# GNN node-update pipeline: rescheduling the layer-norm tail and the first u1 product across the Scalar, Vector and Tensor engines

A Trainium2 kernel in raw Bass, reviewed for correctness before it was run.

## The reference

~~~python
import numpy as np
import jax
import jax.numpy as jnp
def _softmax(x, axis=-1):
    return jax.nn.softmax(x, axis=axis)
def _gelu(x):
    return jax.nn.gelu(x, approximate=True)
def _silu(x):
    return jax.nn.silu(x)
def _sigmoid(x):
    return jax.nn.sigmoid(x)
def _layernorm(x, axis=-1, eps=1e-05):
    m = jnp.mean(x, axis=axis, keepdims=True)
    v = jnp.var(x, axis=axis, keepdims=True)
    return (x - m) / jnp.sqrt(v + eps)
def _scatter_add(tgt, idx, src, axis=0):
    return tgt.at[idx].add(src)
def _segment_sum(src, seg, n):
    return jax.ops.segment_sum(src, seg, n)
kernel_name = 'mk_gnn_resnorm_d1_gnn_r8_cabb2d'
def setup_inputs(seed: int=0):
    np.random.seed(seed)
    _w = jnp.asarray
    def _rec_inputs():
        import jax
        import jax.numpy as jnp
        _gk = jax.random.key(seed)
        x = -0.0005121 + 1.001 * jax.random.normal(jax.random.fold_in(_gk, 1), (6250, 160), jnp.float32)
        _s = jax.random.randint(jax.random.fold_in(_gk, 2), (100000,), 0, 6250, jnp.int32)
        _d = jax.random.randint(jax.random.fold_in(_gk, 3), (100000,), 0, 6250, jnp.int32)
        _loop = jnp.arange(6250, dtype=jnp.int32)
        src = jnp.concatenate([_s, _d, _loop])
        dst = jnp.concatenate([_d, _s, _loop])
        _o = jnp.argsort(dst, stable=True)
        src = src[_o]
        dst = dst[_o]
        edge_attr_4 = 0.000735704 + 1.0001 * jax.random.normal(jax.random.fold_in(_gk, 11), (206250, 4), jnp.float32)
        node_vec1 = -0.00719938 + 0.999885 * jax.random.normal(jax.random.fold_in(_gk, 13), (6250, 1), jnp.float32)
        return (x, src, dst, edge_attr_4, node_vec1)
    x, src, dst, edge_attr_4, node_vec1 = _rec_inputs()
    def _L0_gnn_setup():
        import jax, jax.numpy as jnp
        import numpy as np
        N = 2500
        E = 80000
        INV_SQRT3 = 0.5773502691896258
        INV8 = 0.125
        INV_SQRT32 = 0.17677669529663687
        INV64 = 0.015625
        INV32 = 0.03125
        INV_SQRT2048 = 0.022097086912079608
        key = jax.random.key(seed)
        ks = jax.random.split(key, 16)
        f32 = jnp.float32
        return {'node_features': jax.random.normal(ks[0], (N, 160), f32), 'edge_index': jax.random.randint(ks[1], (2, E), 0, N), 'edge_attr_tensor': jax.random.normal(ks[2], (E, 4), f32), 'node_attr_scalar_raw': jax.random.normal(ks[3], (N, 1), f32), 'Wm_ss': jax.random.normal(ks[4], (64, 64), f32), 'Wm_vv': jax.random.normal(ks[5], (32, 64), f32), 'Wm_sv': jax.random.normal(ks[6], (64, 32), f32), 'Wm_vs': jax.random.normal(ks[7], (32, 32), f32), 'Lm_s': jax.random.normal(ks[8], (64, 64), f32), 'Lm_v': jax.random.normal(ks[9], (32, 32), f32), 'Wu_ss': jax.random.normal(ks[10], (64, 64, 64), f32), 'Wu_vv': jax.random.normal(ks[11], (32, 32, 64), f32), 'Wu_sv': jax.random.normal(ks[12], (64, 32, 32), f32), 'Wu_vs': jax.random.normal(ks[13], (32, 64, 32), f32), 'Lu_s': jax.random.normal(ks[14], (64, 64), f32), 'Lu_v': jax.random.normal(ks[15], (32, 32), f32)}
    _L0_gnn_all = _L0_gnn_setup()
    _L0_gnn_in = {k: v for k, v in _L0_gnn_all.items() if k in ('Wm_ss', 'Wm_vv', 'Wm_sv', 'Wm_vs', 'Lm_s', 'Lm_v', 'Wu_ss', 'Wu_vv', 'Wu_sv', 'Wu_vs', 'Lu_s', 'Lu_v')}
    del _L0_gnn_all
    return {'x': x, 'src': src, 'dst': dst, 'edge_attr_4': edge_attr_4, 'node_vec1': node_vec1, 'L0_gnn_Wm_ss': _L0_gnn_in['Wm_ss'], 'L0_gnn_Wm_vv': _L0_gnn_in['Wm_vv'], 'L0_gnn_Wm_sv': _L0_gnn_in['Wm_sv'], 'L0_gnn_Wm_vs': _L0_gnn_in['Wm_vs'], 'L0_gnn_Lm_s': _L0_gnn_in['Lm_s'], 'L0_gnn_Lm_v': _L0_gnn_in['Lm_v'], 'L0_gnn_Wu_ss': _L0_gnn_in['Wu_ss'], 'L0_gnn_Wu_vv': _L0_gnn_in['Wu_vv'], 'L0_gnn_Wu_sv': _L0_gnn_in['Wu_sv'], 'L0_gnn_Wu_vs': _L0_gnn_in['Wu_vs'], 'L0_gnn_Lu_s': _L0_gnn_in['Lu_s'], 'L0_gnn_Lu_v': _L0_gnn_in['Lu_v']}
def reference(x, src, dst, edge_attr_4, node_vec1, L0_gnn_Wm_ss, L0_gnn_Wm_vv, L0_gnn_Wm_sv, L0_gnn_Wm_vs, L0_gnn_Lm_s, L0_gnn_Lm_v, L0_gnn_Wu_ss, L0_gnn_Wu_vv, L0_gnn_Wu_sv, L0_gnn_Wu_vs, L0_gnn_Lu_s, L0_gnn_Lu_v):
    import jax
    import jax.numpy as jnp
    def _L0_gnn_ref(node_features, edge_index, edge_attr_tensor, node_attr_scalar_raw, Wm_ss, Wm_vv, Wm_sv, Wm_vs, Lm_s, Lm_v, Wu_ss, Wu_vv, Wu_sv, Wu_vs, Lu_s, Lu_v):
        import jax, jax.numpy as jnp
        import numpy as np
        N = 2500
        E = 80000
        INV_SQRT3 = 0.5773502691896258
        INV8 = 0.125
        INV_SQRT32 = 0.17677669529663687
        INV64 = 0.015625
        INV32 = 0.03125
        INV_SQRT2048 = 0.022097086912079608
        n = node_features.shape[0]
        e = edge_attr_tensor.shape[0]
        row, col = (edge_index[0], edge_index[1])
        r_vec = edge_attr_tensor[:, :3]
        dist = edge_attr_tensor[:, 3:4]
        xj = node_features[col]
        s = xj[:, :64]
        v = xj[:, 64:].reshape(e, 32, 3)
        m0 = s @ Wm_ss * dist * INV8 + jnp.einsum('eui,ei->eu', v, r_vec) @ Wm_vv * (INV_SQRT3 * INV_SQRT32)
        m1 = (s @ Wm_sv)[:, :, None] * r_vec[:, None, :] * INV8 + jnp.einsum('eui,uw->ewi', v, Wm_vs) * dist[:, :, None] * INV_SQRT32
        m0 = m0 + s @ Lm_s * INV8
        m1 = m1 + jnp.einsum('eui,uw->ewi', v, Lm_v) * INV_SQRT32
        msg = jnp.concatenate([m0, m1.reshape(e, 96)], axis=-1)
        agg = jax.ops.segment_sum(msg, row, num_segments=n)
        a0 = agg[:, :64]
        a1 = agg[:, 64:].reshape(n, 32, 3)
        xs = node_features[:, :64]
        xv = node_features[:, 64:].reshape(n, 32, 3)
        u0 = jnp.einsum('nu,nv,uvw->nw', xs, a0, Wu_ss) * INV64 + jnp.einsum('nui,nvi,uvw->nw', xv, a1, Wu_vv) * (INV_SQRT3 * INV32)
        u1 = jnp.einsum('nu,nvi,uvw->nwi', xs, a1, Wu_sv) * INV_SQRT2048 + jnp.einsum('nui,nv,uvw->nwi', xv, a0, Wu_vs) * INV_SQRT2048
        u0 = u0 + xs @ Lu_s * INV8
        u1 = u1 + jnp.einsum('nui,uw->nwi', xv, Lu_v) * INV_SQRT32
        upd = jnp.concatenate([u0, u1.reshape(n, 96)], axis=-1)
        return node_features + upd
    edge_index = jnp.stack([src, dst])
    x = _layernorm(x + _L0_gnn_ref(x, edge_index, edge_attr_4, node_vec1, L0_gnn_Wm_ss, L0_gnn_Wm_vv, L0_gnn_Wm_sv, L0_gnn_Wm_vs, L0_gnn_Lm_s, L0_gnn_Lm_v, L0_gnn_Wu_ss, L0_gnn_Wu_vv, L0_gnn_Wu_sv, L0_gnn_Wu_vs, L0_gnn_Lu_s, L0_gnn_Lu_v), axis=-1)
    return x
_drawn_inputs = setup_inputs
def setup_inputs(seed=0):
    import zlib
    import numpy as np
    out = dict(_drawn_inputs(seed))
    spreads = {}
    factors = {}
    for name, (base, spread) in spreads.items():
        noise = np.random.default_rng([zlib.crc32(name.encode()), seed]).standard_normal(out[name].shape)
        drawn = base * np.exp(spread * noise) if base else spread * noise
        out[name] = jnp.asarray(drawn.astype(out[name].dtype))
    for name, factor in factors.items():
        out[name] = (out[name] * factor).astype(out[name].dtype)
    return out
~~~

## The kernel before

This version passed the check below.

Parts that the change does not touch are left out, as marked.

~~~python
from contextlib import ExitStack
import concourse.bass as bass
from concourse import mybir
P = 128
LANE = 4
HALF = LANE // 2
SUPER = P * HALF
SHIFT = SUPER.bit_length() - 1
BITS = P.bit_length() - 1
STEP = 13
FIRST_STEPS = (5, 12)
CHUNK_STEPS = 27
REC = 6
RING = 4
S, V = 64, 32
D = S + 3 * V
SR, VR = 2 * D, 2 * D + 3 * S
SUMS = VR + V
SUMS_A = SUMS // 2
BANK = 512
ZSS, ZU = S * S // BANK, V * V // BANK
PAIRS = ZSS // 2
SRING = URING = 2
PAIR_AT = (0, 1, 2, 1)
PRODS = 4
REGION = 17752
EPS = 1e-5
INV_SQRT3, INV8, INV_SQRT32 = 0.5773502691896258, 0.125, 0.17677669529663687
INV64, INV32, INV_SQRT2048 = 0.015625, 0.03125, 0.022097086912079608
ALU = mybir.AluOpType
ACT = mybir.ActivationFunctionType
F32, BF16 = mybir.dt.float32, mybir.dt.bfloat16
I32, U32, U16 = mybir.dt.int32, mybir.dt.uint32, mybir.dt.uint16
AX_X = mybir.AxisListType.X
# ... lines 35 to 40 left out
def gnn_kernel(nc, x, src, dst, attr, node_vec, Wm_ss, Wm_vv, Wm_sv, Wm_vs, Lm_s, Lm_v,
               Wu_ss, Wu_vv, Wu_sv, Wu_vs, Lu_s, Lu_v, out):
    N, E = x.shape[0], src.shape[0]
    NB = -(-N // P)
    NK = NB + 1 + (NB + 1) % 2
    NU = NB + NB % 2
    NTAIL = N - (NB - 1) * P
    STEPS = -(-(-(-E // P)) // STEP)
    STEPS += STEPS % 2
    COLS = STEPS * STEP
    CHUNK = CHUNK_STEPS * STEP
# ... lines 52 to 56 left out
    FULL = E // COLS
    REST = E - FULL * COLS
    assert FULL == P - 1 and 0 < REST < COLS and NB < NU <= NK
    GROUPS = -(-(P * COLS // SUPER + NK) // (2 * RING)) * 2 * RING
    BATCHES = GROUPS // 2
    assert GROUPS % 2 == 0 and GROUPS // 2 <= BANK and NB <= BATCHES // RING
    SLOTS = GROUPS * SUPER
    table = nc.dram_tensor("edge_table", (SLOTS, REC), F32, kind="Internal").ap()
    batches_of_table = table.rearrange("(q h p j) w -> q p h (j w)", h=2, p=P, j=HALF)
    ctx = ExitStack()
    with ctx:
        def sb(name, shape, dt=F32):
            return ctx.enter_context(nc.sbuf_tensor(name, shape, dt))
        def sem(name):
            return ctx.enter_context(nc.semaphore(name))
        xall = sb("xall", [P, NU, D])
        sums = sb("sums", [P, NK, SUMS])
        residual = xall[:, NB, :]
# ... lines 75 to 103 left out
        FILL = SLOTS // P // 16
# ... lines 105 to 114 left out
        first_group = carve([NK])
        before = carve([NK])
        ones_mat = carve([P])
        lower = carve([P])
# ... lines 119 to 129 left out
        WEIGHTS = S * S // 2 + V * V + V * V // P * S + 4 * D + 3 * V
        AT_WEIGHTS = REGION - GROUPS - WEIGHTS
# ... lines 132 to 163 left out
        psum = ctx.enter_context(nc.psum_tensor("psum", [P, 8, BANK], F32))
# ... lines 165 to 221 left out
        CONSTS = 11
# ... lines 223 to 240 left out
        WLOADS = len(list(weight_loads()))
        @block.sync
        def _(sp):
# ... lines 244 to 279 left out
            with sp.Fori(NB, BATCHES // RING) as i:
                load_records(i)
            pairs = NU // 2
            with sp.Fori(0, pairs - 1) as i:
                sp.wait_ge(s_done, 2 * i + 3)
                sp.dma_start(out[ds(i * 2 * P, 2 * P), :].rearrange("(b p) d -> p b d", p=P),
                             xall[:, ds(i * 2, 2), :]).then_inc(s_store, 16)
            sp.wait_ge(s_done, NU + 1)
            stores = pairs - 1
            for b in range(NU - 2, NB):
                n = min(P, N - b * P)
                sp.dma_start(out[b * P:b * P + n, :], xall[0:n, b, :]).then_inc(s_store, 16)
# ... lines 292 to 294 left out
        def _(pool):
            g = nc.gpsimd
            g.iota(iota[:, :], [[1, P]], base=0, channel_multiplier=0, allow_small_or_imprecise_dtypes=True).then_inc(s_const, 1)
            g.iota(bucket_no, [[1, NK]], base=0, channel_multiplier=0, allow_small_or_imprecise_dtypes=True).then_inc(s_const, 1)
            g.iota(group_no, [[1, GROUPS]], base=0, channel_multiplier=0, allow_small_or_imprecise_dtypes=True).then_inc(s_const, 1)
            g.memset(ones_mat, 1.0).then_inc(s_const, 1)
            g.memset(ones_row, 1.0).then_inc(s_const, 1)
# ... lines 302 to 323 left out
            with pool.Fori(0, BATCHES // RING) as i:
                for r in range(RING):
                    pool.wait_ge(s_rec[r], i * 16 + 16)
                    pool.sem_inc(s_passed, 1)
                    for j in range(LANE):
                        g.indirect_dma_start(
                            out=feat[r][:, j, 0:D], out_offset=None, in_=x,
                            in_offset=bass.IndirectOffsetOnAxis(ap=rec[r][:, j, 4:5].bitcast(U32), axis=0)).then_inc(s_xg[r], 16)
            with pool.Fori(0, NU // 2) as i:
                for p in range(2):
                    xv = blk_x[p][:, S:D].rearrange("p (u i) -> p u i", i=3)
# ... lines 335 to 354 left out
                                g.tensor_tensor(pair[0], pair[0], pair[1], ALU.add).then_inc(s_tree, 1)
                            add_pair(2 * c - 2)
                            pool.wait_ge(s_g, b * 5 + 2 * c)
                            g.tensor_tensor(gm, gm, gt, ALU.add).then_inc(s_g, 1)
                    add_pair(3)
        @block.scalar
        def _(act):
            a = nc.scalar
            act.wait_ge(s_attr, 32)
            act.wait_ge(s_edges, 64)
            def stage(i):
                for h in range(2):
                    cols = ds(i * 2 * STEP + h * STEP, STEP)
                    act.wait_ge(s_slots, i * 2 + h + 1)
                    if type(i) is not int:
                        act.wait_ge(s_scattered[h], i * 16 * STEP)
                    a.activation(stage_rec[h][:, :, 0:4], attr_s[:, cols, :], ACT.Copy)
                    a.activation(stage_rec[h][:, :, 4].bitcast(I32), col_i[:, cols], ACT.Copy)
                    a.activation(stage_rec[h][:, :, 5], row_i[:, cols], ACT.Copy)
                    a.activation(stage_slot[h], slot[:, cols], ACT.Copy).then_inc(s_staged, 1)
            stage(0)
            with act.Fori(1, STEPS // 2) as i:
                stage(i)
            act.wait_ge(s_raw, 32)
            act.wait_ge(s_w, 1)
            a.activation(w_u1.rearrange("p (w v) -> p w v", v=V), raw_u1.rearrange("p (v w) -> p w v", w=V), ACT.Copy,
                         scale=INV_SQRT2048).then_inc(s_turned, 1)
            def times_dist(i):
                for r in range(RING):
                    act.wait_ge(s_xg[r], i * 16 * LANE + 16 * LANE)
                    for j in range(LANE):
                        last = a.activation(feat[r][:, j, D:2 * D], feat[r][:, j, 0:D], ACT.Copy, scale=rec[r][:, j, 3:4])
                    last.then_inc(s_xd, 1)
            with act.Fori(0, BATCHES // RING // 2) as i:
                times_dist(i)
            act.wait_ge(s_wload, 16 * WLOADS)
            a.activation(w_ss, w_ss, ACT.Copy, scale=INV64)
            a.activation(w_vv, w_vv, ACT.Copy, scale=INV_SQRT3 * INV32)
            a.activation(w_sv01, w_sv01, ACT.Copy, scale=INV8)
            a.activation(w_sv2[0:S, :], w_sv2[0:S, :], ACT.Copy, scale=INV8)
            a.activation(w_sv2[S:S + V, :], w_sv2[S:S + V, :], ACT.Copy, scale=INV_SQRT3 * INV_SQRT32)
            for w in (w_lm, w_wm, w_lin):
                a.activation(w[0:S, 0:S], w[0:S, 0:S], ACT.Copy, scale=INV8)
                last = a.activation(w[0:3 * V, S:D], w[0:3 * V, S:D], ACT.Copy, scale=INV_SQRT32)
            last.then_inc(s_wready, 1)
            with act.Fori(BATCHES // RING // 2, BATCHES // RING) as i:
                times_dist(i)
            act.wait_ge(s_added, GROUPS + 2 * RING)
            act.wait_ge(s_x, 16 * NB)
            for h in range(2):
                for z in (xs_low[h][S:P, :], xs_high[h][0:S, :], a0_t[h][0:S, :]):
                    a.activation(z, ident[0:S, :], ACT.Copy, scale=0.0)
            def multiply(b, p, *banks):
                for n in banks:
                    act.wait_ge(s_pair, b * PAIRS + n // 2 + 1)
                    act.wait_ge(s_zs, b * ZSS + n + 1)
                    for k in range(BANK // S):
                        at = n * (BANK // S) + k
                        last = a.activation(prod_ss[n % PRODS][:, k * S:(k + 1) * S], psum[:, n % SRING, k * S:(k + 1) * S], ACT.Copy,
                                            scale=agg[p][:, at:at + 1])
                    last.then_inc(s_sfree, 1)
            def stage_block(b, p):
                if not (type(b) is int and b == 0):
                    act.wait_ge(s_t, b)
                a.activation(blk_sum, sums[:, ds(b, 1), :].rearrange("p o c -> p (o c)"), ACT.Copy)
                if not (type(b) is int and b == 0):
                    act.wait_ge(s_main, b)
                a.activation(blk_x[p], xall[:, ds(b, 1), :].rearrange("p o c -> p (o c)"), ACT.Copy).then_inc(s_blk, 1)
            def copy_turned(b, p):
                act.wait_ge(s_t, b + 1)
                a.activation(xs_low[p][0:S, :], psum[0:S, 5, 3 * P:BANK], ACT.Copy)
                a.activation(xs_high[p][S:P, :], psum[0:S, 5, 3 * P:BANK], ACT.Copy)
                a.activation(flip[:, 0:P], psum[:, 5, 2 * P:3 * P], ACT.Copy)
                a.activation(flip[0:S, P:3 * P], psum[0:S, 5, 0:2 * P], ACT.Copy)
                a.activation(flip[0:3 * V, 3 * P:6 * P], psum[0:3 * V, 4, 0:3 * P], ACT.Copy)
                a.activation(xv_t[p][0:3 * V, :], psum[0:3 * V, 4, 3 * P:BANK], ACT.Copy).then_inc(s_tt, 1)
            def copy_messages(b, p):
                act.wait_ge(s_ag, b + 1)
                if not (type(b) is int and b == 0):
                    act.wait_ge(s_sfree, (b - 1) * ZSS + SRING)
                a.activation(agg[p], psum[:, 6, 0:D], ACT.Copy).then_inc(s_agc, 1)
            def copy_a0(b, p):
                act.wait_ge(s_a0, b + 1)
                a.activation(a0_t[p][S:P, :], psum[0:S, 6, D:D + P], ACT.Copy).then_inc(s_a0c, 1)
            def gram_copies(b):
                for h in range(2):
                    act.wait_ge(s_gt, b * 2 + h + 2)
                    a.activation(gram_t[h], psum[:, 4 + h, :], ACT.Copy).then_inc(s_gtc, 1)
            def deviation(b):
                act.wait_ge(s_var, b + 1)
                a.activation(std, moments[:, 1:2], ACT.Sqrt).then_inc(s_std, 1)
            def block_(b, p, before=True, after=True):
                act.wait_ge(s_agc, b + 1)
                multiply(b, p, 0, 1)
                if before:
                    gram_copies(b - 1)
                multiply(b, p, 2)
                if after:
                    stage_block(b + 1, 1 - p)
                multiply(b, p, 3, 4)
                if after:
                    copy_turned(b + 1, 1 - p)
                multiply(b, p, 5)
                if after:
                    copy_messages(b + 1, 1 - p)
                if before:
                    deviation(b - 1)
                multiply(b, p, 6)
                if after:
                    copy_a0(b + 1, 1 - p)
                multiply(b, p, 7)
            stage_block(0, 0)
            copy_turned(0, 0)
            copy_messages(0, 0)
            copy_a0(0, 0)
            block_(0, 0, False)
            block_(1, 1)
            with act.Fori(1, NU // 2 - 1) as i:
                block_(i * 2, 0)
                block_(i * 2 + 1, 1)
            block_(NU - 2, 0)
            block_(NU - 1, 1, after=False)
            gram_copies(NU - 1)
            deviation(NU - 1)
        @block.vector
        def _(dve):
            v = nc.vector
            for t, w in ((row_i, NB * P), (col_i, 0)):
                last = v.memset(t[:, REST:COLS], w)
            v.memset(attr_s[:, REST:COLS, :], 0.0).then_inc(s_pad, 1)
            v.memset(empty, 0.0).then_inc(s_empty, 1)
            dve.wait_ge(s_empty, 1)
            v.memset(empty[:, :, 5], -1.0).then_inc(s_empty, 2)
            dve.wait_ge(s_edges, 64)
            v.tensor_scalar(slot.bitcast(I32), row_i, BITS, None, ALU.arith_shift_right).then_inc(s_v, 1)
            dve.wait_ge(s_v, 1)
            v.tensor_copy(block_b, slot.bitcast(I32)).then_inc(s_v, 1)
            v.tensor_scalar(row_i, row_i, P - 1, None, ALU.bitwise_and).then_inc(s_v, 1)
            dve.wait_ge(s_v, 3)
            dve.wait_ge(s_const, CONSTS)
            with dve.Fori(0, NK // 2) as k:
                for h in range(2):
                    dve.wait_ge(s_count, 2 * k + h + 1)
                    v.tensor_scalar(junk[h], block_b, bucket_no[:, ds(2 * k + h, 1)], 0.0, ALU.is_equal, ALU.add,
                                    accum_out=count[:, ds(2 * k + h, 1)]).then_inc(s_count, 1)
            dve.wait_ge(s_prefix, 1)
            v.tensor_copy(total_i, psum[:, 0, 0:NK]).then_inc(s_v, 1)
            dve.wait_ge(s_v, 4)
            v.tensor_scalar(total_i, total_i, SUPER - 1, None, ALU.add).then_inc(s_v, 1)
            dve.wait_ge(s_v, 5)
            v.tensor_scalar(total_i, total_i, SHIFT, None, ALU.arith_shift_right).then_inc(s_v, 1)
            dve.wait_ge(s_v, 6)
            v.tensor_copy(groups_f, total_i).then_inc(s_v, 1)
            dve.wait_ge(s_v, 7)
            v.tensor_tensor_scan(first_group, ones_mat[:, 0:NK], groups_f, 0.0, ALU.mult, ALU.add).then_inc(s_v, 1)
            dve.wait_ge(s_v, 8)
            v.tensor_tensor(first_group, first_group, groups_f, ALU.subtract).then_inc(s_start, 1)
            dve.wait_ge(s_start, 1)
            v.tensor_scalar(before, psum[:, 0, NK:2 * NK], -1.0, None, ALU.add).then_inc(s_v, 1)
            dve.wait_ge(s_v, 9)
            v.scalar_tensor_tensor(out=before, in0=first_group, scalar=float(SUPER), in1=before,
                                   op0=ALU.mult, op1=ALU.add).then_inc(s_v, 1)
            dve.wait_ge(s_startT, 1)
            v.tensor_copy(first_col[0:NK, :], psum[0:NK, 1, 0:1]).then_inc(s_v, 1)
            dve.wait_ge(s_v, 11)
            v.tensor_scalar(started[0:NK, :], group_no[0:NK, :], first_col[0:NK, 0:1], None, ALU.is_ge).then_inc(s_began, 1)
            dve.wait_ge(s_gb, 1)
            v.tensor_scalar(group_bucket.rearrange("p (h q) -> p h q", h=2), psum[:, 2:4, 0:GROUPS // 2], -1.0, None, ALU.add).then_inc(s_v, 1)
            rows0 = [t.rearrange("p (k c) -> p k c", c=W0 + 1) for t in (first_same, first_keep, first_scan)]
            same0, keep0, scan0 = rows0
            v.memset(first_keep, 1.0).then_inc(s_first, 1)
            v.tensor_tensor(same0[:, :, 1:], spread(block_b[:, 0:W0], 1, NK), spread(bucket_no, 2, W0), ALU.is_equal)
            dve.wait_ge(s_v, 10)
            v.tensor_copy(same0[:, :, 0], before)
            dve.wait_ge(s_first, 1)
            v.memset(keep0[:, :, 0], 0.0).then_inc(s_first, 1)
            dve.wait_ge(s_first, 2)
            v.tensor_tensor_scan(first_scan, first_keep, first_same, 0.0, ALU.mult, ALU.add).then_inc(s_first, 1)
            dve.wait_ge(s_first, 3)
            v.tensor_copy(before, scan0[:, :, W0])
            v.tensor_tensor(same0[:, :, 1:], same0[:, :, 1:], scan0[:, :, 1:], ALU.mult).then_inc(s_first, 1)
            dve.wait_ge(s_first, 4)
            v.tensor_reduce(slot[:, 0:W0], same0[:, :, 1:].rearrange("p k c -> p c k"), AX_X, ALU.add).then_inc(s_first, 1)
            dve.wait_ge(s_first, 5)
            v.engine_nop().then_inc(s_slots, FIRST_STEPS[0])
            for c, (step0, steps) in enumerate(chunks[1:]):
                width = steps * STEP
                cols = slice(step0 * STEP, step0 * STEP + width)
                with dve.Fori(0, NK // 2) as k:
                    n = k * 8 + c * 4 * NK + 1
                    dve.wait_ge(s_scan, n)
                    for h in range(2):
                        v.tensor_scalar(same[h][:, 0:width], block_b[:, cols], bucket_no[:, ds(k * 2 + h, 1)], None, ALU.is_equal).then_inc(s_scan, 1)
                    for h in range(2):
                        dve.wait_ge(s_scan, n + 1 + h)
                        v.tensor_tensor_scan(scan[h][:, 0:width], ones_row[:, 0:width], same[h][:, 0:width], before[:, ds(k * 2 + h, 1)], ALU.mult, ALU.add).then_inc(s_scan, 1)
                    for h in range(2):
                        dve.wait_ge(s_scan, n + 3 + 3 * h)
                        dve.sem_inc(s_passed, 1)
                        v.tensor_copy(before[:, ds(k * 2 + h, 1)], scan[h][:, width - 1:width]).then_inc(s_scan, 1)
                        v.copy_predicated(slot[:, cols], same[h][:, 0:width], scan[h][:, 0:width]).then_inc(s_scan, 1)
                dve.wait_ge(s_scan, (c + 1) * 4 * NK + 1)
                v.engine_nop().then_inc(s_slots, steps)
            v.memset(sums[:, :, :], 0.0).then_inc(s_sums0, 1)
            dve.wait_ge(s_sums0, 1)
            v.engine_nop().then_inc(s_added, 2 * RING)
            for h in range(2):
                dve.wait_ge(s_scattered[h], 16 * STEP * (STEPS // 2))
            for t in (w_lm, w_wm, w_sv01, w_sv2, w_lin):
                last = v.memset(t, 0.0)
            last.then_inc(s_w, 1)
            def batch(i, r, add=lambda h: None):
                x_dist, s_r, v_r = feat[r][:, :, 0:2 * D], feat[r][:, :, SR:VR], feat[r][:, :, VR:SUMS]
                dve.wait_ge(s_xg[r], i * 16 * LANE + 16 * LANE)
                v.tensor_tensor(vprod[r].rearrange("p j (u i) -> p j u i", i=3),
                                x_dist[:, :, S:D].rearrange("p j (u i) -> p j u i", i=3),
                                spread(rec[r][:, :, 0:3], 2, V), ALU.mult).then_inc(s_vp, 1)
                add(0)
                v.tensor_tensor(s_r.rearrange("p j (i u) -> p j i u", u=S), spread(x_dist[:, :, 0:S], 2, 3),
                                spread(rec[r][:, :, 0:3], 3, S), ALU.mult)
                v.tensor_tensor(hot[r], spread(iota[:, :], 1, LANE), spread(rec[r][:, :, 5], 2, P), ALU.is_equal)
                dve.wait_ge(s_vp, i * RING + r + 1)
                v.tensor_reduce(v_r, vprod[r].rearrange("p j (u i) -> p j u i", i=3), AX_X, ALU.add).then_inc(s_xr, 1)
                add(1)
            def add_group(q, r, h):
                bucket = dve.value_load(group_bucket[0:1, ds(2 * q + h, 1)], min_val=0, max_val=NK - 1)
                dve.wait_ge(s_grp, 2 * q + h + 1)
                dve.wait_ge(s_added, 2 * q + h + 2 * RING)
                to = sums[:, ds(bucket, 1), :].rearrange("p o (z c) -> p (o z) c", c=SUMS_A)
                bank = 4 * (r % 2) + 2 * h
                v.tensor_tensor(to, to, psum[:, bank:bank + 2, 0:SUMS_A], ALU.add).then_inc(s_added, 1)
            for r in range(RING):
                if r < 2:
                    batch(0, r)
                else:
                    batch(0, r, lambda h: add_group(r - 2, r - 2, h))
            with dve.Fori(1, BATCHES // RING) as i:
                for r in range(RING):
                    batch(i, r, lambda h: add_group(i * RING + r - 2, (r - 2) % RING, h))
            for q in (BATCHES - 2, BATCHES - 1):
                for h in range(2):
                    add_group(q, q % RING, h)
            dve.wait_ge(s_added, GROUPS + 2 * RING)
            v.engine_nop().then_inc(s_sfree, SRING)
            v.engine_nop().then_inc(s_ufree, URING)
            v.engine_nop().then_inc(s_pair, PRODS // 2)
            v.engine_nop().then_inc(s_tree, 4)
            dve.wait_ge(s_wready, 1)
            v.tensor_tensor(w_lin[0:3 * V, :], w_lin[0:3 * V, :], residual[0:3 * V, :], ALU.add).then_inc(s_wready, 1)
            def add_last_pairs(b):
                dve.wait_ge(s_pair, b * PAIRS + PAIRS + PRODS // 2)
                v.tensor_tensor(pair[2], pair[2], pair[1], ALU.add).then_inc(s_tree, 1)
            def add_halves(b):
                dve.wait_ge(s_tree, b * 4 + 6)
                v.tensor_tensor(pair[0], pair[0], pair[2], ALU.add).then_inc(s_tree, 1)
            def sum_u0(b, p):
                dve.wait_ge(s_tree, b * 4 + 7)
                v.tensor_reduce(rr[p][:, 0:S], pair[0].rearrange("p (v w) -> p w v", w=S), AX_X, ALU.add).then_inc(s_tree, 1)
            def add_terms(b, p):
                dve.wait_ge(s_tree, b * 4 + 8)
                dve.wait_ge(s_u, b + 1)
                v.tensor_tensor(rr[p], psum[:, 7, 0:D], rr[p], ALU.add).then_inc(s_y, 1)
            def norm_stats(b, p):
                dve.wait_ge(s_y, b * 4 + 1)
                v.bn_stats(stats, rr[p]).then_inc(s_y, 1)
            def norm_moments(b):
                dve.wait_ge(s_y, b * 4 + 2)
                dve.sem_inc(s_passed, 1)
                v.bn_aggr(moments, stats).then_inc(s_y, 1)
            def add_eps(b):
                dve.wait_ge(s_y, b * 4 + 3)
                v.tensor_scalar(moments[:, 1:2], moments[:, 1:2], EPS, None, ALU.add).then_inc(s_var, 1)
            def invert_deviation(b):
                dve.wait_ge(s_std, b + 1)
                v.reciprocal(rstd, std).then_inc(s_y, 1)
            def normalize(b, p):
                dve.wait_ge(s_y, b * 4 + 4)
                to = xall[:, ds(b, 1), :].rearrange("p o c -> p (o c)")
                v.tensor_scalar(to[:, 0:S], rr[p][:, 0:S], moments[:, 0:1], rstd, ALU.subtract, ALU.mult)
                v.tensor_scalar(to[:, S:D].rearrange("p (w i) -> p i w", i=3), rr[p][:, S:D].rearrange("p (i w) -> p i w", i=3),
                                moments[:, 0:1], rstd, ALU.subtract, ALU.mult).then_inc(s_done, 1)
            def multiply_u1(b, p, z):
                k = z % 2
                other = blk_x[p][:, S:D].rearrange("p (u i) -> p i u", i=3) if k else \
                    agg[p][:, S:D].rearrange("p (i v) -> p i v", i=3)
                to = prod_u.rearrange("p (i w k) -> p i w k", i=3, k=2 * V)[:, :, :, k * V:(k + 1) * V]
                dve.wait_ge(s_zu, b * 2 * ZU + z + 1)
                for i in range(3):
                    last = v.tensor_tensor(to[:, i], psum[:, 2 + z % URING, :].rearrange("p (w k) -> p w k", k=V),
                                           spread(other[:, i], 1, BANK // V), ALU.mult)
                last.then_inc(s_ufree, 1)
            def reduce_u1(b, p, n, signal):
                rr1 = rr[p][:, S:D].rearrange("p (i w) -> p i w", w=V)
                W1 = BANK // V
                dve.wait_ge(s_ufree, b * 2 * ZU + URING + 2 * n + 2)
                v.tensor_reduce(rr1[:, :, n * W1:(n + 1) * W1], prod_u.rearrange("p (i w k) -> p i w k", i=3, k=2 * V), AX_X,
                                ALU.add).then_inc(signal, 1)
            def block_(b, p, before=True, before2=True):
                c, cp = b - 1, 1 - p
                dve.wait_ge(s_agc, b + 1)
                dve.wait_ge(s_main, b + 1)
                multiply_u1(b, p, 0)
                if before2:
                    normalize(b - 2, p)
                if before:
                    add_last_pairs(c)
                multiply_u1(b, p, 1)
                if before:
                    add_halves(c)
                reduce_u1(b, p, 0, s_red)
                if before:
                    sum_u0(c, cp)
                dve.wait_ge(s_red, b + 1)
                multiply_u1(b, p, 2)
                if before:
                    add_terms(c, cp)
                multiply_u1(b, p, 3)
                if before:
                    norm_stats(c, cp)
                reduce_u1(b, p, 1, s_main)
                if before:
                    norm_moments(c)
                    add_eps(c)
                    invert_deviation(c)
            block_(0, 0, False, False)
            block_(1, 1, True, False)
            with dve.Fori(1, NU // 2) as i:
                block_(i * 2, 0)
                block_(i * 2 + 1, 1)
            normalize(NU - 2, 0)
            dve.wait_ge(s_main, NU + 1)
            add_last_pairs(NU - 1)
            add_halves(NU - 1)
            sum_u0(NU - 1, 1)
            add_terms(NU - 1, 1)
            norm_stats(NU - 1, 1)
            norm_moments(NU - 1)
            add_eps(NU - 1)
            invert_deviation(NU - 1)
            normalize(NU - 1, 1)
        @block.tensor
        def _(pe):
            t = nc.tensor
            pe.wait_ge(s_const, CONSTS)
            pe.wait_ge(s_count, NK + 2)
            t.matmul(psum[:, 0, 0:NK], ones_mat, count, start=True, stop=True)
            t.matmul(psum[:, 0, NK:2 * NK], lower, count, start=True, stop=True).then_inc(s_prefix, 1)
            pe.wait_ge(s_start, 1)
            t.transpose(psum[0:NK, 1, 0:P], first_group, ident[:, :]).then_inc(s_startT, 1)
            pe.wait_ge(s_began, 1)
            for h in range(2):
                last = t.matmul(psum[:, 2 + h, 0:GROUPS // 2], ones_mat[0:NK, :],
                                started[0:NK, h * GROUPS // 2:(h + 1) * GROUPS // 2], start=True, stop=True)
            last.then_inc(s_gb, 1)
            with pe.Fori(0, BATCHES // RING) as i:
                for r in range(RING):
                    q = i * RING + r
                    pe.wait_ge(s_xr, q + 1)
                    pe.wait_ge(s_xd, q + 1)
                    for h in range(2):
                        pe.wait_ge(s_added, 2 * q + h + 2 * RING - 3)
                        for z in range(2):
                            for j in range(HALF):
                                last = t.matmul(psum[:, 4 * (r % 2) + 2 * h + z, 0:SUMS_A], hot[r][:, h * HALF + j, :],
                                                feat[r][:, h * HALF + j, z * SUMS_A:(z + 1) * SUMS_A],
                                                start=(j == 0), stop=(j == HALF - 1), skip_group_check=True)
                        last.then_inc(s_grp, 1)
            pe.wait_ge(s_wready, 2)
            pe.wait_ge(s_added, GROUPS + 2 * RING)
            weight_of = [(w_sv01, S, D), (w_lm[:, 0:S], 0, S), (w_wm[:, 0:S], 0, S), (w_lm[:, S:D], S, D), (w_wm[:, S:D], S, D), (w_sv2, 0, D)]
            turned = [(P, 2 * D, 5, 2 * P, 0), (S, 0, 5, 0, P), (S, D, 5, P, 2 * P), (3 * V, S, 4, 0, 3 * P),
                      (3 * V, D + S, 4, P, 4 * P), (3 * V, 2 * D + 2 * S, 4, 2 * P, 5 * P)]
            def turn(b, p):
                pe.wait_ge(s_blk, b + 1)
                for rows, c, bank, to, _ in turned:
                    t.transpose(psum[0:rows, bank, to:to + P], blk_sum[:, c:c + rows], ident[:, :])
                t.transpose(psum[0:S, 5, 3 * P:4 * P], blk_x[p][:, 0:S], ident[:, :])
                t.transpose(psum[0:3 * V, 4, 3 * P:4 * P], blk_x[p][:, S:D], ident[:, :]).then_inc(s_t, 1)
            def messages(b, p):
                pe.wait_ge(s_tt, b + 1)
                for n, (rows, _, _, _, at) in enumerate(turned):
                    w, c0, c1 = weight_of[n]
                    last = t.matmul(psum[:, 6, c0:c1], flip[0:rows, at:at + P], w[0:rows, :],
                                    start=(n == 0), stop=(n == len(turned) - 1), skip_group_check=True)
                last.then_inc(s_ag, 1)
            def turn_a0(b, p):
                pe.wait_ge(s_const, CONSTS)
                pe.wait_ge(s_agc, b + 1)
                t.transpose(psum[0:S, 6, D:D + P], agg[p][:, 0:S], ident[:, :]).then_inc(s_a0, 1)
            def product_s(b, p, *banks):
                for n in banks:
                    pe.wait_ge(s_sfree, b * ZSS + n + 1)
                    t.matmul(psum[:, n % SRING, :], (xs_high if n % 2 else xs_low)[p], w_ss[:, n // 2 * BANK:(n // 2 + 1) * BANK],
                             start=True, stop=True).then_inc(s_zs, 1)
            def product_u(b, p, z):
                n, k = z // 2, z % 2
                if k:
                    pe.wait_ge(s_a0c, b + 1)
                pe.wait_ge(s_ufree, b * 2 * ZU + z + 1)
                t.matmul(psum[:, 2 + z % URING, :], (a0_t if k else xs_low)[p], w_u1[:, n * BANK:(n + 1) * BANK],
                         start=True, stop=True).then_inc(s_zu, 1)
            def turn_gram(b):
                pe.wait_ge(s_g, b * 5 + 5)
                for c in range(8):
                    last = t.transpose(psum[:, 4 + c // 4, c % 4 * P:c % 4 * P + P], gram[:, c * P:(c + 1) * P], ident[:, :])
                    if c % 4 == 3:
                        last.then_inc(s_gt, 1)
            def other_terms(b, p, first_block=False):
                if not first_block:
                    pe.wait_ge(s_y, (b - 1) * 4 + 1)
                pe.wait_ge(s_gtc, b * 2 + 3)
                to = psum[:, 7, 0:D]
                t.matmul(to[:, 0:S], xs_low[p][0:S, :], w_lin[0:S, 0:S], start=True, stop=False, skip_group_check=True)
                t.matmul(to[:, S:D], xv_t[p][0:3 * V, :], w_lin[0:3 * V, S:D], start=False, stop=False, skip_group_check=True)
                for c in range(8):
                    last = t.matmul(to[:, 0:S], gram_t[c // 4][:, c % 4 * P:c % 4 * P + P], w_vv[:, c, :],
                                    start=False, stop=(c == 7), skip_group_check=True)
                last.then_inc(s_u, 1)
            def block_(b, p, before=True, after=True, first_before=False):
                product_u(b, p, 0)
                product_s(b, p, 0)
                product_u(b, p, 1)
                product_s(b, p, 1)
                if before:
                    turn_gram(b - 1)
                product_s(b, p, 2, 3)
                if before:
                    other_terms(b - 1, 1 - p, first_before)
                product_s(b, p, 4)
                product_u(b, p, 2)
                if after:
                    turn(b + 1, 1 - p)
                product_u(b, p, 3)
                product_s(b, p, 5)
                if after:
                    messages(b + 1, 1 - p)
                product_s(b, p, 6)
                if after:
                    turn_a0(b + 1, 1 - p)
                product_s(b, p, 7)
            turn(0, 0)
            messages(0, 0)
            turn_a0(0, 0)
            block_(0, 0, False)
            block_(1, 1, first_before=True)
            with pe.Fori(1, NU // 2 - 1) as i:
                block_(i * 2, 0)
                block_(i * 2 + 1, 1)
            block_(NU - 2, 0)
            block_(NU - 1, 1, after=False)
            turn_gram(NU - 1)
            other_terms(NU - 1, 1)
_INS = ['x', 'src', 'dst', 'edge_attr_4', 'node_vec1', 'L0_gnn_Wm_ss', 'L0_gnn_Wm_vv', 'L0_gnn_Wm_sv', 'L0_gnn_Wm_vs',
        'L0_gnn_Lm_s', 'L0_gnn_Lm_v', 'L0_gnn_Wu_ss', 'L0_gnn_Wu_vv', 'L0_gnn_Wu_sv', 'L0_gnn_Wu_vs', 'L0_gnn_Lu_s',
        'L0_gnn_Lu_v']
def kernel(**inputs):
    import numpy as _np
    import concourse.bacc as _bacc
    from concourse import mybir as _mybir
    from concourse.bass_utils import run_bass_kernel_spmd as _run
    nc = _bacc.Bacc("TRN2", target_bir_lowering=False, num_devices=1)
    arrays, args = {}, []
    for name in _INS:
        a = _np.ascontiguousarray(inputs[name])
        arrays[f"in_{name}_dram"] = a
        args.append(nc.dram_tensor(f"in_{name}_dram", a.shape, _mybir.dt.from_np(a.dtype), kind="ExternalInput").ap())
    out = nc.dram_tensor("out_0_dram", inputs['x'].shape, _mybir.dt.float32, kind="ExternalOutput").ap()
    gnn_kernel(nc, *args, out)
    r = _run(nc, [arrays], core_ids=[0])
    return r.results[0]["out_0_dram"]
~~~

## The change

The change shortens stalls in the software-pipelined update loop. The square root and reciprocal of the layer norm move one block later, so the Vector engine no longer ends a block waiting for the Scalar engine; `deviation(b - 2)`, `invert_deviation(b - 2)` and `normalize(b - 2, p)` now run early in block `b`. The Tensor engine issues `product_u(b + 1, 1 - p, 0)` at the end of block `b`, so the Vector engine finds its first operand ready when the next block starts. Prologue and epilogue calls are adjusted so that every block still gets each step once.

~~~diff
--- before.py
+++ after.py
@@ -442,11 +442,14 @@
                     a.activation(gram_t[h], psum[:, 4 + h, :], ACT.Copy).then_inc(s_gtc, 1)
             def deviation(b):
                 act.wait_ge(s_var, b + 1)
                 a.activation(std, moments[:, 1:2], ACT.Sqrt).then_inc(s_std, 1)
-            def block_(b, p, before=True, after=True):
+            def block_(b, p, before=True, before2=True, after=True):
                 act.wait_ge(s_agc, b + 1)
-                multiply(b, p, 0, 1)
+                multiply(b, p, 0)
+                if before2:
+                    deviation(b - 2)
+                multiply(b, p, 1)
                 if before:
                     gram_copies(b - 1)
                 multiply(b, p, 2)
                 if after:
@@ -456,26 +459,25 @@
                     copy_turned(b + 1, 1 - p)
                 multiply(b, p, 5)
                 if after:
                     copy_messages(b + 1, 1 - p)
-                if before:
-                    deviation(b - 1)
                 multiply(b, p, 6)
                 if after:
                     copy_a0(b + 1, 1 - p)
                 multiply(b, p, 7)
             stage_block(0, 0)
             copy_turned(0, 0)
             copy_messages(0, 0)
             copy_a0(0, 0)
-            block_(0, 0, False)
-            block_(1, 1)
+            block_(0, 0, False, False)
+            block_(1, 1, True, False)
             with act.Fori(1, NU // 2 - 1) as i:
                 block_(i * 2, 0)
                 block_(i * 2 + 1, 1)
             block_(NU - 2, 0)
             block_(NU - 1, 1, after=False)
             gram_copies(NU - 1)
+            deviation(NU - 2)
             deviation(NU - 1)
         @block.vector
         def _(dve):
             v = nc.vector
@@ -653,13 +655,15 @@
                 c, cp = b - 1, 1 - p
                 dve.wait_ge(s_agc, b + 1)
                 dve.wait_ge(s_main, b + 1)
                 multiply_u1(b, p, 0)
+                if before:
+                    add_last_pairs(c)
+                if before2:
+                    invert_deviation(b - 2)
+                multiply_u1(b, p, 1)
                 if before2:
                     normalize(b - 2, p)
-                if before:
-                    add_last_pairs(c)
-                multiply_u1(b, p, 1)
                 if before:
                     add_halves(c)
                 reduce_u1(b, p, 0, s_red)
                 if before:
@@ -674,14 +678,14 @@
                 reduce_u1(b, p, 1, s_main)
                 if before:
                     norm_moments(c)
                     add_eps(c)
-                    invert_deviation(c)
             block_(0, 0, False, False)
             block_(1, 1, True, False)
             with dve.Fori(1, NU // 2) as i:
                 block_(i * 2, 0)
                 block_(i * 2 + 1, 1)
+            invert_deviation(NU - 2)
             normalize(NU - 2, 0)
             dve.wait_ge(s_main, NU + 1)
             add_last_pairs(NU - 1)
             add_halves(NU - 1)
@@ -770,9 +774,8 @@
                     last = t.matmul(to[:, 0:S], gram_t[c // 4][:, c % 4 * P:c % 4 * P + P], w_vv[:, c, :],
                                     start=False, stop=(c == 7), skip_group_check=True)
                 last.then_inc(s_u, 1)
             def block_(b, p, before=True, after=True, first_before=False):
-                product_u(b, p, 0)
                 product_s(b, p, 0)
                 product_u(b, p, 1)
                 product_s(b, p, 1)
                 if before:
@@ -790,12 +793,14 @@
                     messages(b + 1, 1 - p)
                 product_s(b, p, 6)
                 if after:
                     turn_a0(b + 1, 1 - p)
+                    product_u(b + 1, 1 - p, 0)
                 product_s(b, p, 7)
             turn(0, 0)
             messages(0, 0)
             turn_a0(0, 0)
+            product_u(0, 0, 0)
             block_(0, 0, False)
             block_(1, 1, first_before=True)
             with pe.Fori(1, NU // 2 - 1) as i:
                 block_(i * 2, 0)
~~~

## The check

The check is the build for the chip, then a run in the instruction-level simulator with its race detector on. The run must end, and the outputs must be finite and agree with the reference within bounds. The ways it can end:

A. it passes
B. a data race: two accesses to the same memory (SBUF, PSUM or DRAM) that nothing orders, a PSUM bank conflict among them
C. a semaphore race: a wait that different increments can meet, or an increment or clear that is not ordered with a wait and can change what the wait sees
D. deadlock or hang: instructions wait on each other for ever, whether the build finds the cycle, the simulator stops, or the run times out
E. NaN or inf turns up in an output or on the way
F. wrong values: finite, but they differ from the reference by more than the check allows
G. a read of memory that was never written or still holds another tile's data, or an access out of bounds
H. the build refuses the kernel: no space, an operand or instruction that the hardware rules do not allow, or a check of the builder such as low-precision accumulation
I. the chip stops the program with an error

## The review, before the run

Sizes: N = 6250 gives NB = 49 and NU = 50. ZSS = 8, 2·ZU = 4, PAIRS = 4.

**Counts of `s_y`.** Only the Vector engine increments it. In block b the order is now `invert_deviation(b-2)` to 4b-4, `add_terms(b-1)` to 4b-3, stats to 4b-2 and moments to 4b-1. These match the waits `b*4+1` to `b*4+4` and the `(b - 1) * 4 + 1` wait in `other_terms`. Safe.

**`deviation`.** Blocks 2 to 49 run deviations 0 to 47, and the tail runs 48 and 49. The positional calls `block_(0, 0, False, False)` and `block_(1, 1, True, False)` fit the new signature, and `after=False` is a keyword. Safe.

**`std`, `rstd`, `moments`.**
- `invert_deviation(b-2)` waits `s_std >= b-1`. That follows `add_eps(b-2)`, which comes after `normalize(b-3)`, so overwriting `rstd` is ordered.
- `norm_moments(b-1)` follows the `s_std` wait. It also waits for `norm_stats(b-1)`, which is issued after `normalize(b-2)`. Safe.

**Early `product_u(b+1, 0)`.**
- It waits `s_ufree >= 4b+5`. With URING = 2 credits, that is the completion of `multiply_u1(b,2)`, the last reader of bank 2. `multiply_u1(b,3)` reads bank 3.
- `xs_low[1-p]` is covered by the `s_tt` wait in `messages(b+1)`, earlier in the PE stream.
- `s_zu` still rises in z order and totals 200. Safe.

**Deadlock.**
- Vector block b stops at `invert_deviation(b-2)` until the Scalar engine passes `multiply(b,0)`. That needs `product_s(b,0)`, now first in the PE block, and pool pair (b-1,2).
- Neither needs anything later in Vector block b.
- `deviation(b-2)` needs only the end of Vector block b-1.
- PE reaches `product_u(b+1,0)` after `product_u(b,2)`, which feeds the `multiply_u1(b,2)` it waits for.
- The tail `gram_copies(49)`, `deviation(48)`, `invert_deviation(48)` has no cycle. Safe.

**`rr[p]`, the doubtful place.** `normalize(b - 2, p)` reads all of `rr[p]`. Later in the same block, `reduce_u1(b, p, 0, s_red)` writes 16 columns in each of the three components of `rr[p][:, S:D]`. Parity is equal, so it is the same buffer.

The only wait in `reduce_u1` is `dve.wait_ge(s_ufree, b * 2 * ZU + URING + 2 * n + 2)`, which is 4b+4 for n = 0. That value is the completion of `multiply_u1(b,1)`.

Before the change, `normalize` stood ahead of `multiply_u1(b, p, 1)`. In-order completion therefore let that wait cover the read. Now `normalize` stands after `multiply_u1(b, p, 1)`.

Between the two accesses there is only `add_halves`. Its `s_tree >= 4(b-1)+6` is met by the pool and by `add_last_pairs`, which was issued before `normalize`. The `s_done` increment of `normalize` is not waited on by the Vector engine. So no semaphore orders this read before this write. The first occurrence is b = 2: `normalize(0, 0)` against `reduce_u1(2, 0, 0)`.

Issue order alone may be enough on silicon. The Trainium skill's page "VectorE: DVE Perf Modes" measures stale data only for same-engine read-after-write and does not settle write-after-read.

The kernel itself suggests that the detector wants a semaphore:
- `s_red` appears to exist only so that `multiply_u1(b,2)` waits for the Vector engine's own reduce before overwriting `prod_u`.
- The never-read `junk[h]` is double-buffered and still waits on `s_count`.
- `same[h]` is not rewritten until `s_scan` shows its last readers finished.

No visible Vector overwrite in the earlier version lacks such cover. The values would probably come out right, so a report of an unordered access would come first.

**Numerics and layout.** Arithmetic, shapes and initialisation are unchanged.

Least trust: the new position of `normalize` relative to `multiply_u1(b, p, 1)` and `reduce_u1(b, p, 0, s_red)`.

Chances: A 22%, B 69%, C 2%, D 3%, E 1%, F 1%, G 1%, H 1%, I 0%.

Forecast: B

## The result

The version failed with a data race.

~~~text
RaceCondition: Single-core race (core 0)
WRITE(region) without proper synchronization with prior op READ(region) which is DVE instruction #3708, but this WRITE is only synchronized with DVE instructions through #3706.
Prior Instruction I-2445 : DVE TensorScalarPtr out=[dt.float32@xall_set:R[DVE_tmp_2443][[8000, 128], [1, 3], [3, 32]]] in=[dt.float32@region_set+5344:[[17752, 128], [1, 96]], dt.float32@region_set+17672:[[17752, 128], [1, 1]], dt.float32@region_set+17688:[[17752, 128], [1, 1]]] op0=AluOpType.subtract reverse0=False op1=AluOpType.mult reverse1=False apply_transpose=False is_tensor_scalar_addr=False is_scalar_tensor_tensor=False is_tensor_tensor_scan=False negate_second_output=False  update:S[block_done]++1
Current Instruction I-2451 : DVE TensorReduce wait:S[u1_banks_used]>=R[DVE_tmp_2448] out=[dt.float32@region_set+5344:[[17752, 128], [32, 3], [1, 16]]] in=[dt.float32@region_set+9184:[[17752, 128], [64, 48], [1, 64]]] op=AluOpType.add axis=AxisListType.X  update:S[products_reduced]++1
~~~

## The repair

A later version passed the same check. Against the failing version:

~~~diff
--- before.py
+++ after.py
@@ -659,18 +659,20 @@
                 if before:
                     add_last_pairs(c)
                 if before2:
                     invert_deviation(b - 2)
                 multiply_u1(b, p, 1)
                 if before2:
                     normalize(b - 2, p)
                 if before:
                     add_halves(c)
+                if before2:
+                    dve.wait_ge(s_done, b)
                 reduce_u1(b, p, 0, s_red)
                 if before:
                     sum_u0(c, cp)
                 dve.wait_ge(s_red, b + 1)
                 multiply_u1(b, p, 2)
                 if before:
                     add_terms(c, cp)
                 multiply_u1(b, p, 3)
                 if before:
~~~

## Why

The fault is a write-after-read hazard between two Vector instructions on `rr[p]`.

The reader is the second instruction of `normalize(b - 2, p)`, which reads `rr[p][:, S:D]`. The writer is `reduce_u1(b, p, 0, s_red)`, which writes 16 columns in each of the three components of `rr[p][:, S:D]`. Blocks b-2 and b have the same parity, so both use the same buffer.

The message matches this pair field by field.
- The prior instruction reads `region_set+5344` over `[1, 96]`, which is 3·V columns. It writes `xall_set` with a column step of 3 and updates `block_done`, as the second `normalize` instruction does.
- The current instruction is a `TensorReduce` that writes `region_set+5344` with `[32, 3], [1, 16]` and updates `products_reduced`. BANK // V is 16, and the write starts where the read starts, so n is 0.

The only wait in `reduce_u1` is `dve.wait_ge(s_ufree, b * 2 * ZU + URING + 2 * n + 2)`. ZU is 2 and URING is 2, so the threshold for n = 0 is 4b+4. `s_ufree` starts with 2 credits and gains 4 per block, so `multiply_u1(b, p, 1)` raises it to exactly 4b+4. The wait therefore proves that everything up to that multiply has finished on the Vector engine, and nothing after it.

In the passing version `normalize` was issued before `multiply_u1(b, p, 1)`, so the wait covered its read. The change issues `normalize` after that multiply. The code order is now `multiply_u1(b, p, 1)`, `normalize(b - 2, p)`, `add_halves(c)`, `reduce_u1(b, p, 0, s_red)`.

The wait in `add_halves` is met by the pool's pair sum and by `add_last_pairs`, which precede `normalize` or run on another engine. It adds no cover.

The instruction numbers agree. `normalize` has two instructions; if the second is #3708 and the first #3707, the last instruction of `multiply_u1(b, p, 1)` is #3706, the point through which the tool says the write is synchronised.

The repair adds two lines, `if before2:` and `dve.wait_ge(s_done, b)`, ahead of the reduce. `normalize(b - 2)` is the (b-1)-th to increment `s_done`. The sync engine's waits, `2 * i + 3` for a pair of blocks and `NU + 1` at the end, show that the counter carries one increment more than the `normalize` calls. So the value b means that `normalize(b - 2)` has completed.

The wait puts the finished read before the write, so it cures the hazard and does not merely hide it. The repair contains nothing else.

The later version passed with the rest of the change in place. The moved `deviation` and `invert_deviation` calls and the early `product_u(b + 1, 1 - p, 0)` therefore did not cause the failure.

The evidence leaves some points open. The message does not print the loop trip. By the code the first pair of this kind is at b = 2, `normalize(0, 0)` against `reduce_u1(2, 0, 0, s_red)`. Where the extra `s_done` increment is made is not visible. Whether the failing version would have given right values is also not shown, because the detector stopped the run.

## On a chip

Nothing shown settles whether it would do harm. The Trainium skill's page "VectorE: DVE Perf Modes" measures stale data for a same-engine read-after-write without a semaphore and finds that one intervening Vector instruction removes it; it reports no write-after-read case. Here the reader is issued first and `add_halves` stands between the two, so harm looks unlikely, but that is inference from the code and was not run.

## The review in hindsight

The review was right about both the class and the place. The deciding step was computing the wait in `reduce_u1` as 4b+4, identifying that value with the completion of `multiply_u1(b,1)`, and seeing that `normalize` had moved to the far side of that multiply. It then closed the other routes: the `s_tree` wait in `add_halves`, and the `s_done` increment that the Vector engine never waited on. That increment is the one the repair uses.

The review also used the passing kernel's own same-engine waits as evidence that the detector does not accept issue order alone for a Vector overwrite of a Vector read, and the message bears this out.

The review says `normalize` "reads all of `rr[p]`", which is true of its two instructions together. Only the second, on columns S to D, meets the reduce's write; the first reads columns that this reduce does not touch.

## What to carry to other kernels

When a compute instruction moves within one engine's stream, list the later waits that covered it only because it stood before the instruction that raises the semaphore. For each such wait, compute the threshold, name the instruction that reaches it, and check that the moved instruction is still issued before that one. A double buffer indexed by parity needs this check whenever its last reader slides later into the block that refills it.
